# A change to a kernel

A Trainium2 kernel in raw Bass. Each change is traced through the code before it is run; then its result is given, and at the end why.

## The inputs

From the reference program:

~~~python
kernel_name = 'mk_seq_preln_d1_jaxref_r8_412ad1'
_drawn_inputs = setup_inputs
def setup_inputs(seed: int=0):
    np.random.seed(seed)
    _w = jnp.asarray
    def _L0_attn_setup():
        import jax, jax.numpy as jnp
        import numpy as np
        HIDDEN = 256
        N_HEADS = 16
        HEAD_DIM = HIDDEN // N_HEADS
        def rotate_half(x):
            x1, x2 = jnp.split(x, 2, axis=-1)
            return jnp.concatenate([-x2, x1], axis=-1)
        key = jax.random.key(seed)
        k0, k1, k2, k3, k4 = jax.random.split(key, 5)
        B, S = (1, 256)
        scale = 1.0 / np.sqrt(HIDDEN)
        return {'hidden_states': jax.random.normal(k0, (B, S, HIDDEN), dtype=jnp.float32), 'Wq': jax.random.normal(k1, (HIDDEN, HIDDEN), dtype=jnp.float32) * scale, 'Wk': jax.random.normal(k2, (HIDDEN, HIDDEN), dtype=jnp.float32) * scale, 'Wv': jax.random.normal(k3, (HIDDEN, HIDDEN), dtype=jnp.float32) * scale, 'Wo': jax.random.normal(k4, (HIDDEN, HIDDEN), dtype=jnp.float32) * scale, 'gate': jnp.zeros((1, N_HEADS, 1, 1), dtype=jnp.float32)}
    _L0_attn_in = _L0_attn_setup()
    def _L0_ffn_setup():
        import jax, jax.numpy as jnp
        import numpy as np
        B, S, H, F, E, K = (2, 128, 256, 688, 8, 2)
        key = jax.random.key(seed)
        k0, k1, k2, k3, k4 = jax.random.split(key, 5)
        x = jax.random.normal(k0, (B, S, H), dtype=jnp.float32)
        router_w = jax.random.normal(k1, (E, H), dtype=jnp.float32) * 0.02
        gate_w = jax.random.normal(k2, (E, F, H), dtype=jnp.float32) * 0.02
        up_w = jax.random.normal(k3, (E, F, H), dtype=jnp.float32) * 0.02
        down_w = jax.random.normal(k4, (E, H, F), dtype=jnp.float32) * 0.02
        return {'x': x, 'router_w': router_w, 'gate_w': gate_w, 'up_w': up_w, 'down_w': down_w}
    _L0_ffn_in = _L0_ffn_setup()
    _d = {'L0_attn_hidden_states': _L0_attn_in['hidden_states'], 'L0_attn_Wq': _L0_attn_in['Wq'], 'L0_attn_Wk': _L0_attn_in['Wk'], 'L0_attn_Wv': _L0_attn_in['Wv'], 'L0_attn_Wo': _L0_attn_in['Wo'], 'L0_attn_gate': _L0_attn_in['gate'], 'L0_ffn_router_w': _L0_ffn_in['router_w'], 'L0_ffn_gate_w': _L0_ffn_in['gate_w'], 'L0_ffn_up_w': _L0_ffn_in['up_w'], 'L0_ffn_down_w': _L0_ffn_in['down_w']}
    _x0 = _d['L0_attn_hidden_states']
    _d['L0_attn_hidden_states'] = jax.random.normal(jax.random.fold_in(jax.random.key(seed), 1), (1, 1024, 256), dtype=_x0.dtype)
    del _x0
    return _d
def setup_inputs(seed=0):
    import zlib
    import numpy as np
    out = dict(_drawn_inputs(seed))
    spreads = {'L0_attn_gate': (0.0, 0.8)}
    factors = {'L0_ffn_router_w': 3.276,
     'L0_ffn_gate_w': 2.879,
     'L0_ffn_up_w': 2.855,
     'L0_ffn_down_w': 2.86}
    for name, (base, spread) in spreads.items():
        noise = np.random.default_rng([zlib.crc32(name.encode()), seed]).standard_normal(out[name].shape)
        drawn = base * np.exp(spread * noise) if base else spread * noise
        out[name] = jnp.asarray(drawn.astype(out[name].dtype))
    for name, factor in factors.items():
        out[name] = (out[name] * factor).astype(out[name].dtype)
    return out
~~~

## The kernel

This version passes the check below. Parts that the changes do not touch are left out, as marked.

~~~python
import math
from contextlib import ExitStack
import concourse.bass as bass
from concourse import mybir
from concourse.alu_op_type import AluOpType as ALU
import numpy as np
ACT = mybir.ActivationFunctionType
F32, BF16, U32, I32 = mybir.dt.float32, mybir.dt.bfloat16, mybir.dt.uint32, mybir.dt.int32
AX = mybir.AxisListType
P = 128
T, H, NH = 1024, 256, 16
HD = H // NH
TT, HB = T // P, H // P
HALF = T // 2
# ... lines 15 to 20 stand in the diff
ENDS = 3
TILES = ([("A", e) for e in range(E - ENDS)]
         + [t for m in range(E // PER) for t in [("B", PER * m + j) for j in range(PER)] + [("M", m)]]
         + [("A", e) for e in range(E - ENDS, E)])
NT = len(TILES)
GATED = [t for t in range(NT) if TILES[t][0] != "M"]
ROWS_IN = sorted(range(NT), key=lambda t: t - PER - 0.5 if TILES[t][0] == "M" else t)
WIDE = P + UR
NHID = 5
DIRECT = NT - ENDS
# ... lines 31 to 33 left out
NSLOT = (E * T) + P
ROW = H + 3
EPS = 1e-5
NQ = NH // 4
UNITS = 2 * NQ
STEPS = 32
GROUPS = 6
QPART = [0, 0, 1, 1, 0, 2]
KPART = [0, 1, 0, 1, 2, 0]
# ... lines 43 to 46 left out
C_ID, C_MASK, C_TRI, C_LTI, C_J, C_IOTA = 0, 128, 256, 384, 448, 456
# ... lines 48 to 50 left out
C_LIST = C_TOK + TT
NCONST = C_LIST + E
def constants():
# ... lines 54 to 60 stand in the diff
    c[:, C_J:C_J + MORE] = CAP + np.arange(MORE) * P
    c[:, C_IOTA:C_IOTA + E] = e
    c[:, C_COUNT:C_COUNT + NMORE] = np.arange(NMORE)
    c[:, C_PAD] = T + p
    c[:, C_TOK:C_TOK + TT] = np.arange(TT) * P + p[:, None]
# ... lines 66 to 72 stand in the diff
        WORDS = 53200
        mem = ctx.enter_context(nc.sbuf_tensor("mem", [P, WORDS], F32))
        psum = ctx.enter_context(nc.psum_tensor("psum", [P, 8, 512], F32))
        def words(at, *shape, dt=F32, parts=P):
            n = int(np.prod(shape))
            v = mem[0:parts, at:at + (n if dt != BF16 else n // 2)]
            if dt != F32:
                v = v.bitcast(dt)
            names = "abcd"[:len(shape)]
            if len(shape) > 1:
                v = v.rearrange(f"p ({' '.join(names)}) -> p {' '.join(names)}",
                                **dict(zip(names, shape)))
            return v
        G = 0
# ... lines 87 to 93 left out
        wqkv = words(G + 6144, 3, HB, H)
        kT = words(G + 7680, HB, T)
        qT = words(G + 9728, HB, T)
        parts = words(G + 11776, 2, 3, HB, T, dt=BF16)
        tmp = words(G + 17920, 4, HALF)
# ... lines 99 to 105 left out
        osb = words(late, 2, HALF)
        combT = words(late + 1024, HB, HALF)
        xn2T = words(late + 1024, HB, HALF)
        A = E * HB * 2 * F
# ... lines 110 to 115 stand in the diff
        RESID_1 = [resid[:, 0, 1], resid[:, 1, 1], resid[:, 1, 0]]
        yt = words(A + 12288, NY + 1, H)
        hidT_more = words(A + 12288 + (NY + 1) * H, NHID - 3, len(FB), WIDE)
        assert (NY + 1) * H + (NHID - 3) * len(FB) * WIDE <= 4096
        tmp_odd = words(A + 14336, 4, HALF)
        exp_q = words(A + 14336, HB, T)
        at = [A + 16384]
# ... lines 123 to 137 left out
        xn2 = keep(4, K, ROW)
# ... lines 139 to 192 left out
        at[0] = b_v
# ... lines 194 to 196 left out
        act_g = keep(2, 3, WIDE)
        act_end = keep(WIDE)
# ... lines 199 to 205 stand in the diff
            return ctx.enter_context(nc.semaphore(name))
        x_in = [sem(f"x_in{i}") for i in range(4)]
        w_in = [sem(f"w_in{i}") for i in range(3)]
        rope_in, ident_in, const_in, gate_in, wo_in, router_in = (sem(n) for n in
# ... lines 210 to 222 stand in the diff
            ("neg_ready", "relu_ready", "nexp_ready", "feat_ready"))
        kft_ps, kft_ready, st_ps, st_ready, lin_ps, lin_ready = (sem(n) for n in
            ("kft_ps", "kft_ready", "st_ps", "st_ready", "lin_ps", "lin_ready"))
        gexp_ready = sem("gexp_ready")
        k0_in, k_in, q_in = sem("k0_in"), sem("k_in"), sem("q_in")
        sc_ps, max_ready, mhl_ready, mT_ready, mrow_in = (sem(n) for n in
            ("sc_ps", "max_ready", "mhl_ready", "mT_ready", "mrow_in"))
        sct_ps, exp_ready, av_ps, osb_ready, v_staged = (sem(n) for n in
            ("sct_ps", "exp_ready", "av_ps", "osb_ready", "v_staged"))
        oT_ps, oT_read = sem("oT_ps"), sem("oT_read")
        combT_ps, combT_ready, wo_ps, x2_ready, xn2_ready, xn2T_ps, xn2T_ready = (sem(n) for n in
            ("combT_ps", "combT_ready", "wo_ps", "x2_ready", "xn2_ready", "xn2T_ps", "xn2T_ready"))
        lg_ps, lg_read, top_ready, pexp_ready, chosen_ready, rank_ps = (sem(n) for n in
            ("lg_ps", "lg_read", "top_ready", "pexp_ready", "chosen_ready", "rank_ps"))
        slot_ready, more_ready = sem("slot_ready"), sem("more_ready")
        more_in, more_x_ps, more_x, more_gu, more_silu, more_hid, more_y, more_yt, more_taken, more_added, more_done = (
            sem(n) for n in ("more_in", "more_x_ps", "more_x", "more_gu", "more_silu", "more_hid",
# ... lines 240 to 246 stand in the diff
        y_ps, y_ready, y_added = sem("y_ps"), sem("y_ready"), sem("y_added")
        out_done = sem("out_done")
# ... lines 249 to 255 stand in the diff
        def attention(eng, steps):
            for t in range(PEEL):
                steps(0, t)
            with eng.Fori(0, NQ // 2) as i:
# ... lines 260 to 263 left out
        LW = P + 8
# ... lines 265 to 312 left out
        def loads(x):
# ... lines 314 to 319 stand in the diff
            kind, e = TILES[t]
            if kind != "M":
                return [GATED.index(t)]
            return [GATED.index(TILES.index(("B", n))) for n in experts(t)]
# ... lines 324 to 340 left out
        def _(sp):
# ... lines 342 to 345 left out
            sp.dma_start(const[:, P:], const_d[:, P:]).then_inc(const_in, 16)
# ... lines 347 to 409 stand in the diff
                max_rows(u + 1, (u + 1) % 4)
            for u in (UNITS - 2, UNITS - 1):
# ... lines 412 to 416 left out
            def load_xg(x):
                kind, e = TILES[ROWS_IN[x]]
                if kind == "M":
                    for j in range(PER):
                        row = (PER * e + j) * T + 2 * P
                        sp.dma_start(xg[UR * j:UR * j + UR, x % 2], xg_d[row:row + UR, :]).then_inc(xg_in[x % 2], 16)
                else:
                    row = e * T + (P if kind == "B" else 0)
                    sp.dma_start(xg[:, x % 2], xg_d[row:row + P, :]).then_inc(xg_in[x % 2], 16)
            start_sum(0)
            sp.dma_start(sum_d[T:], x[:, 0]).then_inc(sum_init, 16)
            sp.wait_ge(v_staged, UNITS)
# ... lines 429 to 438 left out
            def copy_out():
                sp.dma_start(out_v.rearrange("(p n) h -> p (n h)", p=P),
                             sum_d[0:T].rearrange("(p n) h -> p (n h)", p=P)).then_inc(out_done, 16)
# ... lines 442 to 448 left out
            with sp.If(some):
                sp.wait_ge(more_again, 16 * ENDS)
                with sp.Fori(0, NMORE) as i:
                    with sp.If_lt(sp.to_reg(i), more):
                        row = sp.value_load(row_i[0:1, bass.ts(i, 1)], min_val=0, max_val=E * T)
                        sp.dma_start(xg[:, 0], xg_d[bass.ds(row, P), :]).then_inc(more_in, 16)
                        e = sp.value_load(ex_i[0:1, bass.ts(i, 1)], min_val=0, max_val=E - 1)
                        for to, src in gate_up_pieces(gu[:, 0], gu_d[:, bass.ds(e, 1)].rearrange("p o b f -> p (o b) f")):
                            sp.dma_start(to, src).then_inc(more_in, 16)
# ... lines 458 to 462 left out
        def _(pool):
# ... lines 464 to 468 left out
            pool.memset(max_ones[:, NQ * T:], MINUS_ONES).then_inc(ones_set, 1)
# ... lines 470 to 473 left out
            for g in range(4):
                reciprocal_root(slice(2 * g, 2 * g + 2), g + 1)
            def stage_v(u, sl, qd):
# ... lines 477 to 482 stand in the diff
            pool.wait_ge(relu_ready, 1)
            pool.wait_ge(nexp_ready, 1)
            nc.gpsimd.tensor_tensor(kfeat, relu, exp_k, ALU.add).then_inc(feat_ready, 1)
            pool.wait_ge(relu_ready, 2)
            pool.wait_ge(nexp_ready, 2)
            nc.gpsimd.tensor_tensor(qfeat, qfeat, exp_q, ALU.add).then_inc(feat_ready, 1)
            c = cols(1)
            pool.wait_ge(hi_ready[2], 1)
            pool.wait_ge(feat_ready, 1)
            nc.gpsimd.tensor_tensor(resid_3, qT[:, :, c], parts[:, 1, 0, :, c], ALU.subtract).then_inc(res_ready[2], 1)
            pool.wait_ge(mid_ready[2], 1)
            nc.gpsimd.tensor_tensor(parts[:, 1, 2, :, c], resid_3, parts[:, 1, 1, :, c],
                                    ALU.subtract).then_inc(lo_ready[2], 1)
            for i, (lo, hi) in enumerate(((0, 8), (8, 16))):
                pool.wait_ge(lin_inv, 1)
                src, g = lin_raw[:, lo:hi], slice(lo, hi)
                nc.gpsimd.tensor_tensor(lin_g[:, g].rearrange("p (n b) h -> p n (b h)", b=HB),
                                        lin_r[:, g].rearrange("p (n b) h -> p n (b h)", b=HB),
                                        gate.unsqueeze(1).to_broadcast([P, (hi - lo) // HB, NH]),
                                        ALU.mult).then_inc(pool_step, 1)
                pool.wait_ge(pool_step, i + 1)
                nc.gpsimd.tensor_tensor(lin.rearrange("p n (b h c) -> p (n b) h c", b=HB, c=HD)[:, g],
# ... lines 505 to 538 stand in the diff
                for n in range(4):
                    for k in range(K):
                        pool.indirect_dma_start(
                            out=xg_d, out_offset=bass.IndirectOffsetOnAxis(ap=slot[:, hf, k, n:n + 1], axis=0),
                            in_=xn2[:, n, k], in_offset=None).then_inc(scattered[hf], 16)
# ... lines 544 to 547 left out
            for u in (UNITS - 2, UNITS - 1):
                pool.wait_ge(av_ps, 8 * (u - 1))
# ... lines 550 to 553 left out
            pool.wait_ge(xg_filled, 16 * (E + 1))
            scatter(0)
            load_gate_up(NQ + 2)
            def load_down(chunks):
                for c in chunks:
                    pool.dma_start(dn[0:FB[c], c], dn_d[FO[c]:FO[c] + FB[c]]).then_inc(dn_in, 16)
            def add_rows(t, k, to, done):
                pool.indirect_dma_start(
                    out=to, out_offset=bass.IndirectOffsetOnAxis(ap=token_y[:, t, k:k + 1], axis=0),
                    in_=yt[:, t % NY if t < NT else NY], in_offset=None, compute_op=ALU.add).then_inc(done, 16)
            def add_y(t):
# ... lines 565 to 569 left out
                for k in range(K if shared(t) else 1):
                    if k:
                        pool.wait_ge(y_added, 16 * adds(t) - 16)
                    add_rows(t, k, sum_d if t < DIRECT else out_v, y_added)
# ... lines 574 to 579 stand in the diff
            pool.wait_ge(lg_ps, 2)
            for to, src in gate_up_pieces(gu[:, E - 1], gu_d[:, E - 1]):
                pool.dma_start(to, src).then_inc(gu_in, 16)
# ... lines 583 to 589 left out
            with pool.If(some):
                pool.wait_ge(y_added, 16 * adds(NT - 1))
                for t in range(DIRECT, NT):
                    if t > DIRECT:
                        pool.wait_ge(more_again, 16 * (t - DIRECT))
# ... lines 595 to 601 left out
        def _(act):
            act.dma_start(wqkv[:, 0], w_d[:, 0]).then_inc(w_in[0], 16)
            act.dma_start(gate, gate_d.to_broadcast([P, NH])).then_inc(gate_in, 16)
            act.wait_ge(x_in[3], 16)
            act.dma_start(rope, rope_d).then_inc(rope_in, 16)
# ... lines 607 to 612 stand in the diff
                    nc.scalar.copy(xnT[:, b, cols(hf)], psum[:, 2 * hf + b]).then_inc(xnT_ready, 1)
            def hi_part(i, b):
                w, hf = QK_IDX[i]
                return nc.scalar.copy(parts[:, w, 0, b, cols(hf)], (kT, qT)[w][:, b, cols(hf)])
# ... lines 617 to 619 left out
            def v_copy(j):
                act.wait_ge(v_ps, j + 1)
                nc.scalar.copy(v[:, 2 * j:2 * j + 2, :, 0:P],
                               psum[:, 4 + j].rearrange("p (n b c) -> p n b c", n=2, b=HB)).then_inc(v_ready, 1)
            for i in range(3):
                act.wait_ge(rope_0, i + 1)
                hi_part(i, 0).then_inc(hi_ready[0], 1)
# ... lines 627 to 657 stand in the diff
                act.wait_ge(lin_ps, j + 1)
                g0, m = LIN[j][0], len(LIN[j])
                nc.scalar.copy(lin_raw[:, g0:g0 + m],
                               psum[:, LIN_BANK[j], 0:m * LW].rearrange("p (g c) -> p g c", g=m)).then_inc(lin_ready, 1)
            def turned_copy(hf, n):
                if n < 2:
                    act.wait_ge(combT_ps, 2 * hf + n + 1)
                    nc.scalar.copy(combT[:, n], psum[:, bank(hf, n)]).then_inc(combT_ready, 1)
                else:
                    act.wait_ge(xn2T_ps, 2 * hf + n - 1)
                    nc.scalar.copy(xn2T[:, n - 2], psum[:, bank(hf, n + 2)]).then_inc(xn2T_ready, 1)
            def osb_copy(u, par):
                act.wait_ge(av_ps, 8 * u + 8)
                act.wait_ge(lin_scaled, 2)
                nc.scalar.copy(osb[:, par], psum[:, 6]).then_inc(osb_ready, 1)
            def steps(i, t):
                u, r, n = place(i, t)
                if t % 4 == 0 and t >= 8:
                    act.wait_ge(av_ps, 16 * i + t // 4 - 1)
                act.wait_ge(sct_ps, n + 1)
                nc.scalar.activation(prob[:, t % 8], psum[:, score_bank(n, t)], ACT.Exp,
                                     scale=HD ** -0.5).then_inc(exp_ready, 1)
                if r == 3 and t > 3:
                    osb_copy(u - 1, (t // STEPS - 1) % 2)
                if isinstance(n, int) and n in POST:
# ... lines 683 to 688 stand in the diff
            def silu(half, n):
                m = 3 - half
                ins = nc.scalar.activation(act_g[:, half, 0:m, 0:n], psum[:, 2 * half, 0:m * n].rearrange("p (c t) -> p c t", c=m),
# ... lines 692 to 698 left out
            def tile_silu(g):
                for half in range(2):
                    act.wait_ge(gu_ps, 2 * g + half + 1)
                    silu(half, wide(g)).then_inc(silu_ready, 1)
# ... lines 703 to 712 left out
            tile_weigh(0)
# ... lines 714 to 720 stand in the diff
            some = act.value_load(more_i[0:1, 0:1], min_val=0, max_val=1)
            more = act.value_load(more_i[0:1, 1:2], min_val=0, max_val=NMORE)
            with act.If(some):
                with act.Fori(0, NMORE) as i:
# ... lines 725 to 731 left out
        def _(dve):
# ... lines 733 to 738 left out
            def spreads(lo, hi):
# ... lines 740 to 742 left out
                V.tensor_scalar(rstd[:, lo:hi], mv[:, lo:hi, 1], EPS, None, ALU.add).then_inc(var_ready, 1)
            def normalise(i):
                dve.wait_ge(rstd_ready, i + 1)
                for n in (2 * i, 2 * i + 1):
                    V.tensor_scalar(xn[:, n], x[:, n], mv[:, n, 0:1], rstd[:, n:n + 1],
                                    ALU.subtract, ALU.mult).then_inc(xn_ready, 1)
            V.memset(max_ones[:, 0:NQ * T], MINUS_ONES).then_inc(kst_set, 1)
# ... lines 750 to 764 left out
            V.tensor_copy(xn2[:, 0, 0, H + 1:H + 2], const[:, C_PAD:C_PAD + 1]).then_inc(xg_set, 1)
            dve.wait_ge(gexp_ready, 1)
            link(V.tensor_scalar(gate_1, gate_e, 1.0, None, ALU.add))
            link(V.reciprocal(gate, gate_1))
            link(V.tensor_tensor(omg, gate, gate_e, ALU.mult))
            dve.wait_ge(rope_in, 16)
# ... lines 771 to 777 stand in the diff
            def rotated(i, b):
                w, hf = QK_IDX[i]
                m = (tmp, tmp_odd)[i % 2]
                return V.tensor_tensor((kT, qT)[w][:, b, cols(hf)], m[:, 2 * b], m[:, 2 * b + 1],
                                       ALU.add if b else ALU.subtract)
# ... lines 783 to 827 stand in the diff
                if s % 2:
                    dve.wait_ge(sc_ps, pair + 1)
                    V.tensor_reduce(mx[:, par, k:k + 1], banks(2 * (k % 2), 2), AX.X, ALU.max).then_inc(max_ready, 1)
                if s == STEPS - 1:
# ... lines 832 to 834 left out
                    V.tensor_tensor(mhl[:, 1], mx[:, par], mhl[:, 0], ALU.subtract).then_inc(mhl_ready, 1)
# ... lines 836 to 838 left out
            def mask_state():
                dve.wait_ge(st_ps, 4)
                src = psum[:, 4, 0:HB * LW].rearrange("p (b c) -> p b c", b=HB)
# ... lines 842 to 849 left out
            def mix(u, qd, hf):
                o = psum[:, 7].rearrange("p (b j c) -> p b j c", b=4, j=4)
                dve.wait_ge(oT_ps, u + 1)
                V.reciprocal(den_r, o[:, :, :, HD]).then_inc(oT_read, 1)
                dve.wait_ge(oT_read, 4 * u + 1)
                om = omg.rearrange("p (q j) -> p q j", q=NQ)[:, qd]
                V.tensor_tensor(den_g, den_r, om.unsqueeze(1).to_broadcast([P, 4, 4]), ALU.mult).then_inc(oT_read, 1)
# ... lines 857 to 862 left out
                src = lin[:, 4 * hf:4 * hf + 4].rearrange("p n (q c) -> p q n c", q=NQ)[:, qd]
# ... lines 864 to 963 left out
            def xgT_copy(x):
# ... lines 965 to 972 left out
                if kind == "B":
                    j = e % PER
                    dve.wait_ge(xgT_ready, ROWS_IN.index(TILES.index(("M", e // PER))) + 1)
                    V.tensor_copy(xgT[:, par, :, P:], xgT_m[:, :, UR * j:UR * j + UR])
                turned_x(par).then_inc(xgT_ready, 1)
            def times(half, slot, n):
# ... lines 979 to 981 left out
                if half:
                    ins = V.tensor_tensor(hidT(slot)[0:FB[5], 5, 0:n], act_end[0:FB[5], 0:n],
                                          psum[FB[5]:, 2, 2 * n:3 * n], ALU.mult)
                return ins
            def hidden(g):
                for half in range(2):
# ... lines 988 to 993 stand in the diff
                dve.wait_ge(xgT_ready, x + 1)
# ... lines 995 to 1076 left out
        def _(pe):
            def mm(*a, **k):
                return nc.tensor.matmul(*a, **k)
            pe.wait_ge(ident_in, 16)
            for hf in range(2):
                pe.wait_ge(xn_ready, 4 * hf + 4)
                for b in range(HB):
                    for n in range(4):
                        ins = nc.tensor.transpose(psum[:, 2 * hf + b, n * P:(n + 1) * P],
                                                  xn[:, 4 * hf + n, b * P:(b + 1) * P], ident)
# ... lines 1087 to 1103 stand in the diff
                    ins = mm(psum[:, 4 + n // 2, (n % 2) * H:(n % 2 + 1) * H], xnT[:, b, n * P:(n + 1) * P],
# ... lines 1105 to 1110 stand in the diff
                for n in range(4):
                    ins = nc.tensor.transpose(psum[:, 4 + 2 * b + g, n * P:(n + 1) * P],
                                              kfeat[:, b, (4 * g + n) * P:(4 * g + n + 1) * P], ident)
                ins.then_inc(kft_ps, 1)
            def lin_state(b, g):
                pe.wait_ge(kft_ready, 2 * b + g + 1)
                pe.wait_ge(ones_set, 2)
                for n in range(4 * g, 4 * g + 4):
                    ins = mm(psum[:, 4, b * LW:(b + 1) * LW], kfeat_tok[:, n, b * P:(b + 1) * P], v[:, n, b],
                             start=(n == 0), stop=(n == TT - 1))
                ins.then_inc(st_ps, 1)
# ... lines 1122 to 1132 left out
            def score(i, t):
                u, s, _ = place(i, t)
# ... lines 1135 to 1137 left out
                if s == 0:
                    pe.wait_ge(q_in, 16 * GROUPS * (u + 1))
# ... lines 1140 to 1194 left out
            def post(hf, f, k):
# ... lines 1196 to 1216 left out
                if f == "xn2T":
                    b = k - 2
                    pe.wait_ge(xn2_ready, 8 * hf + 4)
                    if not hf:
                        pe.wait_ge(xn2T_ready, 1) if b else pe.wait_ge(oT_read, 4 * (NQ + 1))
# ... lines 1222 to 1233 left out
                if f == "rank":
# ... lines 1235 to 1243 left out
                    for n in range(4):
                        ins = mm(o, ones_b, chosen[:, 4 * hf + n], start=(n == 0), stop=(n == 3))
# ... lines 1246 to 1258 stand in the diff
            pe.wait_ge(ones_set, 3)
            def steps(i, t):
# ... lines 1261 to 1272 left out
                if isinstance(n, int) and n == FIRST_X:
                    pe.wait_ge(oT_read, 4 * (UNITS - 1))
# ... lines 1275 to 1284 left out
            def gate_up(g, half, ups=(0, 1)):
                e = TILES[GATED[g]][1]
                if half == 0 and 0 in ups:
                    pe.wait_ge(xgT_ready, ROWS_IN.index(GATED[g]) + 1)
                    pe.wait_ge(gu_in, 48 * needs(g))
                if g and 0 in ups:
                    pe.wait_ge(hid_ready, 2 * g + half - 1)
# ... lines 1292 to 1295 left out
            def turned(par, to):
# ... lines 1297 to 1299 left out
            def turn_x(x):
                pe.wait_ge(xg_in[x % 2], 16 * loads(x))
                if x:
# ... lines 1303 to 1309 stand in the diff
                                 stop=(c == len(FB) - 1), skip_group_check=len(es) > 1)
                return ins
            def down(t):
# ... lines 1313 to 1316 left out
                products(4 + t % 2, [g % NHID for g in gs], experts(t),
                         slice(P, WIDE) if shared(t) else slice(0, P)).then_inc(y_ps, 1)
# ... lines 1319 to 1338 left out
            gate_up(2, 1)
# ... lines 1340 to 1345 stand in the diff
            for g in range(3, len(GATED)):
                for half in range(2):
                    gate_up(g, half)
# ... lines 1349 to 1355 stand in the diff
            some = pe.value_load(more_i[0:1, 0:1], min_val=0, max_val=1)
            more = pe.value_load(more_i[0:1, 1:2], min_val=0, max_val=NMORE)
            with pe.If(some):
                with pe.Fori(0, NMORE) as i:
                    with pe.If_lt(pe.to_reg(i), more):
                        e = pe.value_load(ex_i[0:1, bass.ts(i, 1)], min_val=0, max_val=E - 1)
                        pe.wait_ge(more_in, 64 * i + 64)
                        turned(0, 7).then_inc(more_x_ps, 1)
# ... lines 1364 to 1369 left out
                        products(4 + NT % 2, [0], (e,), slice(0, P)).then_inc(more_y, 1)
# ... lines 1371 to 1395 left out
~~~

## The check

Each version is built for the chip and then run in the instruction-level simulator with its race detector on. The run must end, and the outputs must be finite and agree with the reference within bounds. A version can fail by a data race, a semaphore race, a deadlock, NaN or inf, wrong values, a read of memory that it has not written, or a refusal by the build. The simulator fills memory that was never written with NaN and refuses most reads of bytes that still belong to an earlier tile.

## Change 1, to the kernel above

~~~diff
--- before.py
+++ after.py
@@ -15,6 +15,7 @@
 E, F, K = 8, 688, 2
 FB = [P, P, P, P, 112, 64]
 FO = [sum(FB[:i]) for i in range(len(FB))]
+FK = FB[:5] + [96]
 UR = 32
 PER = P // UR
 CAP = 2 * P + UR
@@ -54,7 +55,7 @@
     c = np.zeros((P, NCONST), np.float32)
     p = np.arange(P)
     c[:, C_ID:C_ID + P] = np.eye(P)
-    c[:, C_MASK:C_MASK + P] = p[:, None] // HD == p[None] // HD
+    c[:, C_MASK:C_MASK + P] = (p // (4 * HD) * 4 + p % 4)[:, None] == p[None] // HD
     c[:, C_TRI:C_TRI + P] = p[:, None] < p[None]
     e = np.arange(E)
     c[:, C_LTI:C_LTI + E * E] = (e[None] <= e[:, None]).reshape(-1)
@@ -66,7 +67,8 @@
     c[:, C_LIST:C_LIST + E] = e * T
     inv_freq = np.float32(1) / np.float32(10000) ** (np.arange(0, H, 2, dtype=np.float32) / np.float32(H))
     angle = inv_freq[:, None] * np.arange(T, dtype=np.float32)[None]
-    return c, np.stack([np.cos(angle), np.sin(angle)], 1).astype(np.float32)
+    turned = p.reshape(-1, 4, HD).transpose(0, 2, 1).reshape(-1)
+    return c, np.stack([np.cos(angle), np.sin(angle)], 1).astype(np.float32)[turned]
 def block_kernel(nc, x_d, w_d, rope_d, const_d, gate_d, router_d, gu_d, dn_d, out_d):
     ctx = ExitStack()
     with ctx:
@@ -110,6 +112,7 @@
         dn = words(A, len(FB), E, H)
         kst = words(A, NQ, 4, T, dt=BF16)
         qst = words(A + 8192, 4, 4, HALF, dt=BF16)
+        w_turned = words(A + 11264, 2, HB, H)
         max_ones = mem[SROWS:SROWS + 2, A:A + 2 * NQ * T]
         prob = words(A + 12288, 8, HALF)
         resid = words(A + 12288, 2, HB, HALF)
@@ -199,7 +202,6 @@
         hidT_first = keep(3, len(FB), WIDE)
         assert at[0] <= b_end, at[0] - b_end
         ident = const[:, C_ID:C_ID + P]
-        parts_d = nc.dram_tensor("parts_d", [2, 3, H, T], BF16).ap()
         xg_d = nc.dram_tensor("xg_d", [NSLOT, ROW], F32).ap()
         sum_d = nc.dram_tensor("sum_d", [T + P, H], F32).ap()
         def sem(name):
@@ -210,13 +212,13 @@
             ("rope_in", "ident_in", "const_in", "gate_in", "wo_in", "router_in"))
         ones_set, kst_set, xg_set, xg_filled = (sem(n) for n in ("ones_set", "kst_set", "xg_set", "xg_filled"))
         dve_step = sem("dve_step")
+        w_turned_ready = sem("w_turned_ready")
         var_ready, rstd_ready, xn_ready, xnT_ps, xnT_ready = (sem(n) for n in
             ("var_ready", "rstd_ready", "xn_ready", "xnT_ps", "xnT_ready"))
-        qk_ps, rope_mul, rope_0, rope_1 = sem("qk_ps"), sem("rope_mul"), sem("rope_0"), sem("rope_1")
+        qk_ps, rope_mul, rope_0, rope_k1, rope_q1 = (sem(n) for n in
+            ("qk_ps", "rope_mul", "rope_0", "rope_k1", "rope_q1"))
         hi_ready, res_ready, mid_ready, lo_ready = ([sem(f"{n}{b}") for b in range(3)] for n in
             ("hi_ready", "res_ready", "mid_ready", "lo_ready"))
-        part_out = [[sem(f"part_out{i}_{s}") for s in range(3)] for i in range(4)]
-        part_out_1 = [sem(f"part_out_1_{i}") for i in range(3)]
         lin_inv, lin_scaled, pool_step = sem("lin_inv"), sem("lin_scaled"), sem("pool_step")
         v_ps, v_ready = sem("v_ps"), sem("v_ready")
         neg_ready, relu_ready, nexp_ready, feat_ready = (sem(n) for n in
@@ -240,7 +242,7 @@
                              "more_y", "more_yt", "more_taken", "more_added", "more_done"))
         more_again = sem("more_again")
         sum_init, scattered = sem("sum_init"), [sem("scattered0"), sem("scattered1")]
-        gu_in, dn_in = sem("gu_in"), sem("dn_in")
+        gu_in, dn_in, dn_set = sem("gu_in"), sem("dn_in"), sem("dn_set")
         xg_in = [sem("xg_in0"), sem("xg_in1")]
         xgT_ps, xgT_ready, gu_ps, silu_ready, hid_ready = (sem(n) for n in
             ("xgT_ps", "xgT_ready", "gu_ps", "silu_ready", "hid_ready"))
@@ -249,7 +251,6 @@
         QK_IDX = [(0, 0), (0, 1), (1, 0), (1, 1)]
         out_v = out_d.rearrange("o n h -> (o n) h")
         x_v = x_d.rearrange("o (n p) h -> p (o n) h", p=P)
-        pv = parts_d.rearrange("w s (b p) t -> w s p b t", p=P)
         banks = lambda i, n: psum[:, i:i + n, :].rearrange("p b c -> p (b c)")
         cols = lambda hf: slice(hf * HALF, (hf + 1) * HALF)
         ALL = STEPS * UNITS
@@ -314,6 +315,10 @@
             return sum(PER if shared(ROWS_IN[n]) else 1 for n in range(x % 2, x + 1, 2))
         def hidT(slot):
             return hidT_first[:, slot] if slot < 3 else hidT_more[:, slot - 3]
+        def downs(g):
+            last = GATED.index(DIRECT - 2)
+            start = GATED[g - 1] if g - 1 != last else DIRECT
+            return range(start, GATED[g] if g != last else DIRECT)
         def wide(g):
             return WIDE if TILES[GATED[g]][0] == "B" else P
         def hidden_of(t):
@@ -347,63 +352,47 @@
             sp.dma_start(wqkv[:, 1], w_d[:, 1]).then_inc(w_in[1], 16)
             sp.dma_start(wo, w_d[:, 3]).then_inc(wo_in, 16)
             sp.dma_start(router, router_d).then_inc(router_in, 16)
-            def parts_out(i):
-                w, hf = QK_IDX[i]
-                b = 0 if i < 3 else slice(0, HB)
-                for s, ready in enumerate((hi_ready, mid_ready, lo_ready)):
-                    if i < 3:
-                        sp.wait_ge(ready[0], i + 1)
-                    else:
-                        sp.wait_ge(ready[2], 1)
-                    sp.dma_start(pv[w, s][:, b, cols(hf)], parts[:, w, s, b, cols(hf)]).then_inc(part_out[i][s], 16)
-            def parts_out_1(i):
-                w, hf = QK_IDX[i]
-                for s, ready in enumerate((hi_ready, mid_ready, lo_ready)):
-                    sp.wait_ge(ready[1], i + 1)
-                    sp.dma_start(pv[w, s][:, 1, cols(hf)], parts[:, w, s, 1, cols(hf)]).then_inc(part_out_1[i], 16)
-            def k_stack(qd, done):
+            def quad_rows(w, part, qd, c):
+                p = qd % 2 * 4 * HD
+                return parts[p:p + 4 * HD, w, part, qd // 2, c]
+            def k_group(g, qd, c, done):
+                sp.dma_start(kst[g * HD:(g + 1) * HD, qd, :, c], quad_rows(0, KPART[g], qd, c)).then_inc(done, 16)
+            def q_group(g, qd, hf, sl):
+                sp.dma_start(qst[g * HD:(g + 1) * HD, sl], quad_rows(1, QPART[g], qd, cols(hf))).then_inc(q_in, 16)
+            def first_stacks(i):
+                for part, ready in enumerate((hi_ready, mid_ready, lo_ready)):
+                    sp.wait_ge(ready[0], i + 1)
+                    for g in range(GROUPS):
+                        if i < 2 and KPART[g] == part:
+                            k_group(g, 0, cols(i), k0_in)
+                        if i == 2 and QPART[g] == part:
+                            q_group(g, 0, 0, 0)
+            def k_stack(qd):
                 for g in range(GROUPS):
-                    src = parts_d[0, KPART[g]].rearrange("(q j r) t -> q r j t", j=4, r=HD)[qd]
-                    sp.dma_start(kst[g * HD:(g + 1) * HD, qd], src).then_inc(done, 16)
-            def q_stack(qd, hf, sl, groups=range(GROUPS)):
-                for g in groups:
-                    src = parts_d[1, QPART[g]].rearrange("(q j r) t -> q r j t", j=4, r=HD)[qd]
-                    sp.dma_start(qst[g * HD:(g + 1) * HD, sl], src[:, :, cols(hf)]).then_inc(q_in, 16)
+                    k_group(g, qd, slice(0, T), k_in)
+            def q_stack(qd, hf, sl):
+                for g in range(GROUPS):
+                    q_group(g, qd, hf, sl)
             def max_rows(u, sl):
                 sp.wait_ge(mT_ready, u + 1)
                 dst = qst[SROWS:SROWS + 2, sl].rearrange("p j (k b q) -> p (j k) b q", b=4, q=32)
                 for b in range(4):
                     sp.dma_start(dst[:, :, b], mT[32 * b:32 * b + 32]).then_inc(mrow_in, 16)
-            parts_out(0)
-            parts_out(1)
-            for i in range(2):
-                for s in range(3):
-                    sp.wait_ge(part_out[i][s], 16)
-            k_stack(0, k0_in)
-            parts_out(2)
-            for s in range(3):
-                sp.wait_ge(part_out[2][s], 16)
-                q_stack(0, 0, 0, [g for g in range(GROUPS) if QPART[g] == s])
             def stacks(qd):
+                k_stack(qd)
                 sp.wait_ge(k_in, 16 * GROUPS * qd)
                 sp.wait_ge(q_in, 16 * GROUPS * qd)
                 q_stack(qd, 0, qd)
-            k_stack(1, k_in)
+            for i in range(3):
+                first_stacks(i)
             stacks(1)
-            for i in range(3):
-                parts_out_1(i)
-            for i in range(3):
-                sp.wait_ge(part_out_1[i], 48)
-            k_stack(2, k_in)
+            sp.wait_ge(lo_ready[1], 3)
+            stacks(2)
             max_rows(0, 0)
-            stacks(2)
-            k_stack(3, k_in)
             stacks(3)
-            parts_out(3)
-            for s in range(3):
-                sp.wait_ge(part_out[3][s], 16)
+            sp.wait_ge(lo_ready[2], 1)
             max_rows(1, 1)
-            with sp.Fori(1, NQ + 1) as u:
+            for u in range(1, NQ + 1):
                 sp.wait_ge(exp_ready, STEPS * u)
                 sp.wait_ge(q_in, 16 * GROUPS * (u + 3))
                 q_stack(u - 1, 1, (u + 3) % 4)
@@ -477,6 +466,28 @@
                 c = qd % 2 * 4 * HD
                 src = v[:, :, qd // 2, c:c + 4 * HD].rearrange("p n (j c) -> p n j c", c=HD)
                 nc.gpsimd.tensor_copy(vst[:, sl, :, :, 0:HD], src).then_inc(v_staged, 1)
+            def fill(lo, hi):
+                pool.dma_start(xg_d[lo:hi].rearrange("(n p) h -> p n h", p=P),
+                               xn2[:, 0, 0:1].to_broadcast([P, (hi - lo) // P, ROW])).then_inc(xg_filled, 16)
+            pool.wait_ge(xg_set, 1)
+            for e in range(3):
+                fill(e * T, (e + 1) * T)
+            for i in (2, 3):
+                w, hf = QK_IDX[i]
+                m = (tmp, tmp_odd)[i % 2]
+                pool.wait_ge(rope_mul, i + 1)
+                nc.gpsimd.tensor_tensor(qT[:, 1, cols(hf)], m[:, 2], m[:, 3], ALU.add).then_inc(rope_q1, 1)
+            pool.wait_ge(lo_ready[0], 2)
+            for i in range(3):
+                w, hf = QK_IDX[i]
+                pool.wait_ge(hi_ready[1], i + 1)
+                nc.gpsimd.tensor_tensor(RESID_1[i], (kT, qT)[w][:, 1, cols(hf)], parts[:, w, 0, 1, cols(hf)],
+                                        ALU.subtract).then_inc(res_ready[1], 1)
+            for i in range(3):
+                w, hf = QK_IDX[i]
+                pool.wait_ge(mid_ready[1], i + 1)
+                nc.gpsimd.tensor_tensor(parts[:, w, 2, 1, cols(hf)], RESID_1[i], parts[:, w, 1, 1, cols(hf)],
+                                        ALU.subtract).then_inc(lo_ready[1], 1)
             pool.wait_ge(v_ready, 4)
             stage_v(0, 0, 0)
             stage_v(1, 1, 1)
@@ -505,34 +516,22 @@
                                         src[:, :, 0:P].rearrange("p g (h c) -> p g h c", c=HD),
                                         lin_g[:, g].unsqueeze(3).to_broadcast([P, hi - lo, 8, HD]),
                                         ALU.mult).then_inc(lin_scaled, 1)
-            pool.wait_ge(xg_set, 1)
             pool.wait_ge(lin_ps, len(LIN))
-            for i in range(4):
-                for s in range(3):
-                    pool.wait_ge(part_out[i][s], 16)
-            for i in range(3):
-                pool.wait_ge(part_out_1[i], 48)
-            def fill(lo, hi):
-                pool.dma_start(xg_d[lo:hi].rearrange("(n p) h -> p n h", p=P),
-                               xn2[:, 0, 0:1].to_broadcast([P, (hi - lo) // P, ROW])).then_inc(xg_filled, 16)
             def load_gate_up(e):
                 pool.wait_ge(mrow_in, 64 * (e + 2))
+                if e == NQ:
+                    pool.wait_ge(q_in, 16 * GROUPS * UNITS)
                 for to, src in gate_up_pieces(gu[:, e], gu_d[:, e]):
                     pool.dma_start(to, src).then_inc(gu_in, 16)
-            for e in range(E):
-                for m in range(2):
-                    pool.wait_ge(av_ps, 4 * (e - e % 2) + 2 * (e % 2) + m + 1)
-                    if m == 0:
-                        fill(e * T, (e + 1) * T)
-                    elif e % 2:
-                        load_gate_up(e // 2)
-                        if e == E - 1:
-                            fill(E * T, NSLOT)
-                if e in (2, 4, 6):
-                    u = e // 2 + 1
-                    stage_v(u, u % 2, u % NQ)
-            pool.wait_ge(av_ps, 8 * NQ)
-            stage_v(NQ + 1, (NQ + 1) % 2, 1)
+            FILLS = [(3, 4), (5,), (6,), (7,)]
+            for u in range(NQ):
+                load_gate_up(u)
+                for e in FILLS[u]:
+                    fill(e * T, (e + 1) * T)
+                if u == NQ - 1:
+                    fill(E * T, NSLOT)
+                pool.wait_ge(av_ps, 8 * u + 8)
+                stage_v(u + 2, u % 2, (u + 2) % NQ)
             load_gate_up(NQ)
             def scatter(hf):
                 pool.wait_ge(slot_ready, hf + 1)
@@ -574,6 +573,8 @@
             pool.wait_ge(sct_ps, LAST)
             load_down((0, 1, 2, 4))
             pool.wait_ge(sct_ps, ALL)
+            pool.memset(dn[FB[5]:FK[5], 5], 0.0).then_inc(dn_set, 1)
+            pool.wait_ge(dn_set, 1)
             load_down((3, 5))
             reciprocal_root(slice(4, 8), 6)
             second_exp(1)
@@ -607,6 +608,10 @@
             act.dma_start(wqkv[:, 2], w_d[:, 2]).then_inc(w_in[2], 16)
             act.wait_ge(gate_in, 16)
             nc.scalar.activation(gate_e, gate, ACT.Exp, scale=-1.0).then_inc(gexp_ready, 1)
+            for w in range(2):
+                act.wait_ge(w_in[w], 16)
+                nc.scalar.copy(w_turned[:, w].rearrange("p b (q r j) -> p (b q) j r", r=HD, j=4),
+                               wqkv[:, w].rearrange("p b (q j r) -> p (b q) j r", j=4, r=HD)).then_inc(w_turned_ready, 1)
             for hf in range(2):
                 for b in range(HB):
                     act.wait_ge(xnT_ps, 2 * hf + b + 1)
@@ -627,31 +632,32 @@
                 act.wait_ge(res_ready[0], i + 1)
                 mid_part(i, 0, resid[:, i % 2, 0]).then_inc(mid_ready[0], 1)
             for i in range(3):
-                act.wait_ge(rope_1, i + 1)
+                act.wait_ge(rope_q1, 1) if i == 2 else act.wait_ge(rope_k1, i + 1)
                 hi_part(i, 1).then_inc(hi_ready[1], 1)
-            v_copy(0)
-            v_copy(1)
+                if i:
+                    v_copy(i - 1)
             act.wait_ge(rope_mul, 4)
             nc.scalar.activation(relu, kT, ACT.Relu).then_inc(relu_ready, 1)
             for i in range(3):
                 act.wait_ge(res_ready[1], i + 1)
                 mid_part(i, 1, RESID_1[i]).then_inc(mid_ready[1], 1)
-            v_copy(2)
-            v_copy(3)
             nc.scalar.activation(exp_k, kT, ACT.Relu, scale=-1.0).then_inc(neg_ready, 1)
             act.wait_ge(neg_ready, 1)
             nc.scalar.activation(exp_k, exp_k, ACT.Exp, scale=-1.0).then_inc(nexp_ready, 1)
-            act.wait_ge(rope_1, 4)
+            v_copy(2)
+            v_copy(3)
+            act.wait_ge(rope_0, 4)
+            act.wait_ge(rope_q1, 2)
             nc.scalar.activation(qfeat, qT, ACT.Relu).then_inc(relu_ready, 1)
             nc.scalar.activation(exp_q, qT, ACT.Relu, scale=-1.0).then_inc(neg_ready, 1)
             act.wait_ge(neg_ready, 2)
             nc.scalar.activation(exp_q, exp_q, ACT.Exp, scale=-1.0).then_inc(nexp_ready, 1)
-            hi_part(3, slice(0, HB)).then_inc(hi_ready[2], 1)
             for i in range(4):
                 b, g = i // 2, i % 2
                 act.wait_ge(kft_ps, i + 1)
                 nc.scalar.copy(kfeat_tok[:, 4 * g:4 * g + 4, b * P:(b + 1) * P],
                                psum[:, 4 + i].rearrange("p (n c) -> p n c", n=4)).then_inc(kft_ready, 1)
+            hi_part(3, slice(0, HB)).then_inc(hi_ready[2], 1)
             act.wait_ge(res_ready[2], 1)
             mid_part(3, slice(0, HB), resid_3).then_inc(mid_ready[2], 1)
             for j in range(len(LIN)):
@@ -683,6 +689,7 @@
                     hf, f, k = POST[n]
                     if f == "copy":
                         turned_copy(hf, k)
+            act.wait_ge(lo_ready[1], 3)
             attention(act, steps)
             osb_copy(UNITS - 1, 1)
             turned_copy(1, 1)
@@ -714,7 +721,7 @@
             tile_weigh(1)
             for g in range(3, len(GATED)):
                 tile_silu(g)
-                for t in range(GATED[g - 1], GATED[g]):
+                for t in downs(g):
                     tile_weigh(t)
             tile_weigh(NT - 1)
             act.wait_ge(more_ready, 2)
@@ -771,7 +778,7 @@
             def turns(i, b):
                 m, p = (tmp, tmp_odd)[i % 2], 4 + 2 * (i % 2)
                 if i >= 2:
-                    dve.wait_ge((rope_0, rope_1)[b], i - 1)
+                    dve.wait_ge((rope_0, rope_k1)[b], i - 1)
                 c = cols(QK_IDX[i][1])
                 V.tensor_tensor(m[:, 2 * b], psum[:, p + b], rope[:, 0, c], ALU.mult)
                 return V.tensor_tensor(m[:, 2 * b + 1], psum[:, p + 1 - b], rope[:, 1, c], ALU.mult)
@@ -783,45 +790,39 @@
             def first_turn(i):
                 dve.wait_ge(qk_ps, i + 1)
                 link(turns(i, 0))
-            def rest(i, b):
+            def rest(i):
                 w, hf = QK_IDX[i]
-                dve.wait_ge(hi_ready[b], i + 1)
-                V.tensor_tensor(resid[:, i % 2, 0] if b == 0 else RESID_1[i], (kT, qT)[w][:, b, cols(hf)],
-                                parts[:, w, 0, b, cols(hf)], ALU.subtract).then_inc(res_ready[b], 1)
-            def low_part(i, b):
+                dve.wait_ge(hi_ready[0], i + 1)
+                V.tensor_tensor(resid[:, i % 2, 0], (kT, qT)[w][:, 0, cols(hf)], parts[:, w, 0, 0, cols(hf)],
+                                ALU.subtract).then_inc(res_ready[0], 1)
+            def low_part(i):
                 w, hf = QK_IDX[i]
-                dve.wait_ge(mid_ready[b], i + 1)
-                V.tensor_tensor(parts[:, w, 2, b, cols(hf)], resid[:, i % 2, 0] if b == 0 else RESID_1[i],
-                                parts[:, w, 1, b, cols(hf)], ALU.subtract).then_inc(lo_ready[b], 1)
+                dve.wait_ge(mid_ready[0], i + 1)
+                V.tensor_tensor(parts[:, w, 2, 0, cols(hf)], resid[:, i % 2, 0], parts[:, w, 1, 0, cols(hf)],
+                                ALU.subtract).then_inc(lo_ready[0], 1)
             def other(i):
                 dve.wait_ge(rope_mul, i + 1)
-                rotated(i, 1).then_inc(rope_1, 1)
+                rotated(i, 1).then_inc(rope_k1, 1)
             first_turn(0)
             rotated(0, 0).then_inc(rope_0, 1)
             turns(0, 1).then_inc(rope_mul, 1)
-            rest(0, 0)
+            rest(0)
             first_turn(1)
-            low_part(0, 0)
+            low_part(0)
             rotated(1, 0).then_inc(rope_0, 1)
             turns(1, 1).then_inc(rope_mul, 1)
-            rest(1, 0)
+            rest(1)
             first_turn(2)
-            low_part(1, 0)
+            low_part(1)
             rotated(2, 0).then_inc(rope_0, 1)
             other(0)
-            rest(2, 0)
+            rest(2)
             turns(2, 1).then_inc(rope_mul, 1)
-            low_part(2, 0)
+            low_part(2)
             other(1)
-            other(2)
             first_turn(3)
             rotated(3, 0).then_inc(rope_0, 1)
             turns(3, 1).then_inc(rope_mul, 1)
-            other(3)
-            for i in range(3):
-                rest(i, 1)
-            for i in range(3):
-                low_part(i, 1)
             def score_side(i, t):
                 u, s, _ = place(i, t)
                 par, k, pair = t // STEPS % 2, s // 2, STEPS * i + t // 2
@@ -988,6 +989,8 @@
                     dve.wait_ge(silu_ready, 2 * g + half + 1)
                     if half == 0 and g >= NHID:
                         dve.wait_ge(y_ps, last_use(g - NHID) + 1)
+                    if half == 0 and g < NHID:
+                        V.memset(hidT(g)[FB[5]:FK[5], 5], 0.0)
                     times(half, g % NHID, wide(g)).then_inc(hid_ready, 1)
             def take_meta(x):
                 t = ROWS_IN[x]
@@ -1087,17 +1090,16 @@
                     ins.then_inc(xnT_ps, 1)
             for i, (w, hf) in enumerate(QK_IDX):
                 pe.wait_ge(xnT_ready, 2 * hf + 2)
-                pe.wait_ge(w_in[w], 16)
+                pe.wait_ge(w_turned_ready, w + 1)
                 if i >= 2:
                     pe.wait_ge(rope_mul, i - 1)
                 for o in range(HB):
                     for b in range(HB):
-                        ins = mm(psum[:, 4 + 2 * (i % 2) + o], wqkv[:, w, b, o * P:(o + 1) * P],
+                        ins = mm(psum[:, 4 + 2 * (i % 2) + o], w_turned[:, w, b, o * P:(o + 1) * P],
                                  xnT[:, b, cols(hf)], start=(b == 0), stop=(b == HB - 1))
                 ins.then_inc(qk_ps, 1)
             pe.wait_ge(w_in[2], 16)
-            pe.wait_ge(xnT_ready, 4)
-            for n in range(TT):
+            def values(n):
                 if n % 4 == 0:
                     pe.wait_ge(rope_mul, 3 + n // 4)
                 for b in range(HB):
@@ -1105,6 +1107,8 @@
                              wqkv[:, 2, b], start=(b == 0), stop=(b == HB - 1))
                 if n % 2:
                     ins.then_inc(v_ps, 1)
+            for n in range(4):
+                values(n)
             def lin_turn(b, g):
                 pe.wait_ge(feat_ready, 1)
                 pe.wait_ge(v_ready, 4)
@@ -1246,13 +1250,15 @@
                     ins.then_inc(rank_ps, 1)
             pe.wait_ge(kst_set, 1)
             pe.wait_ge(ones_set, 4)
-            pe.wait_ge(k0_in, 16 * GROUPS)
+            pe.wait_ge(k0_in, 2 * 16 * GROUPS)
             for s in range(LEAD):
                 score(0, s)
-                if s in (17, 19, 21, 23):
-                    lin_turn((s - 17) // 4, (s - 17) // 2 % 2)
-                if s in (25, 27, 29, 31):
-                    lin_state((s - 25) // 4, (s - 25) // 2 % 2)
+                if s in (3, 5, 7, 9):
+                    values(4 + (s - 3) // 2)
+                if s in (23, 24, 25, 26):
+                    lin_turn((s - 23) // 2, (s - 23) % 2)
+                if s in (31, 32, 33, 34):
+                    lin_state((s - 31) // 2, (s - 31) % 2)
                 if s in LIN_STEP:
                     lin_out(LIN_STEP.index(s))
             pe.wait_ge(lin_ready, 2)
@@ -1303,7 +1309,7 @@
                     pe.wait_ge(xgT_ready, x)
                 turned(x % 2, 6 if shared(ROWS_IN[x]) else 7).then_inc(xgT_ps, 1)
             def products(to, slots, es, r):
-                for c, n in enumerate(FB):
+                for c, n in enumerate(FK):
                     for j, e in enumerate(es):
                         o = slice(0, P) if len(es) == 1 else slice(UR * j, UR * j + UR)
                         ins = mm(psum[o, to, 0:H], hidT(slots[j])[0:n, c, r], dn[0:n, c, e], start=(c == 0),
@@ -1340,6 +1346,7 @@
             post(1, "rank", 0)
             turn_x(3)
             pe.wait_ge(dn_in, 16 * len(FB))
+            pe.wait_ge(dn_set, 1)
             pe.wait_ge(x2_ready, 4)
             down(0)
             down(1)
@@ -1349,7 +1356,7 @@
                 if g + 1 < len(GATED):
                     for n in rows_behind(g):
                         turn_x(n)
-                for t in range(GATED[g - 1], GATED[g]):
+                for t in downs(g):
                     down(t)
             down(NT - 1)
             pe.wait_ge(more_ready, 2)
~~~

### Trace

1. Hunks in order.
 - `FK` with last chunk 96; mask rows and rope rows permuted.
 - `w_turned` at A+11264, 1024 words; `parts_d` dropped; semaphores `w_turned_ready`, `rope_k1`, `rope_q1`, `dn_set`; helper `downs`.
 - SP: SBUF-to-SBUF stacks, and `Fori` becomes a Python loop.
 - Pool: early fills, rope for q block 1, residual and low parts of block 1, a new fill/load/stage loop, a `dn` memset.
 - ACT: weight permutation, reordered `v_copy` and `hi_part(3)`, a wait on `lo_ready[1]`, `downs`.
 - DVE: block 1 work removed, `hidT` memset.
 - PE: reads `w_turned`, splits `values`, moves the `lin_turn`/`lin_state` steps, uses `FK` and `downs`.

2. Permutation. ACT writes `w_turned` column (q r j) from `wqkv` column (q j r). (b q) merges, since b steps 256 = 4·64. So kT partition p holds quad p//64, r = p%64//4, head p%4. `turned` gives q·64 + j·16 + r, the same map. Both blocks share it, so block 0 still pairs with block 1 in the rotation. The mask row head is p//64·4 + p%4, and v columns keep p//16. State rows and qfeat rows permute alike. Values are consistent.

3. Stack DMA. Source is `parts[p:p+64, w, part, qd//2, c]`, partitions r·4+j. Destination is `kst[g*16:(g+1)*16, qd, :, c]`, order r, j, t. Flat order agrees. Are unequal shapes legal? `max_rows` already sends a two-partition destination from 32 source partitions in flat order, and no later SBUF dimension steps partitions here.

4. Stack counts. `first_stacks(0)` and `(1)` give 12 DMAs on `k0_in`: 192 = `2 * 16 * GROUPS`. q gets 96. `stacks(1)`: k_in 96, then q_in ≥ 96, then 192. `stacks(2)`: 192 and 192; `stacks(3)`: 288 and 288, leaving q_in 384. Loop u=1 waits 384, u=4 waits 672; the final value is 768. Each wait needs everything issued so far, so no partial increments satisfy one. Sources: block 0 needs `lo_ready[0]` 1 to 3, block 1 needs `lo_ready[1]` 3, the second q half needs `lo_ready[2]` 1; all are waited for.

5. Does `w_turned` collide with qst? qst spans A+8192 to A+12288 at 1024 words a slot, so `w_turned` is exactly slot 3. `q_stack(3, 0, 3)` writes it after `lo_ready[1]` 3. Pool reaches that only after `rope_mul` 4, which DVE signals after `qk_ps` 4, the last PE read. `max_ones` covers only A to A+8192. Ordered.

6. Rope. `turns(2,1)` overwrites tmp after `rope_k1` 1; `turns(3,1)` overwrites tmp_odd after `rope_k1` 2. Pool reads i=2 after `rope_mul` 3 and i=3 after 4. exp_q overwrites tmp_odd after `rope_q1` 2 and `rope_0` 4. Readers of the whole qT wait on both blocks. Closed.

7. Residuals. `RESID_1[2]` is `resid[:, 1, 0]`, also used by i=1 of block 0. Pool waits `lo_ready[0]` 2 first, so DVE has finished with it. `low_part(2)` reads `resid[:, 0, 0]` before `rope_mul` 4, which ACT waits for. ACT prob writes follow the new `act.wait_ge(lo_ready[1], 3)`. Closed.

8. `values`. n=0..3 write banks 4 and 5 after `rope_mul` 3; n=4..7 write 6 and 7 after 4. They now run at s = 3, 5, 7, 9. Pool's kfeat write still follows `v_ready` 4. ACT's exp_k write now precedes `v_copy(2)`; the placement of exp_k and relu is in left-out lines. Were exp_k over xnT or `wqkv[:, 2]` it would race, but no printed line shows that.

9. Cycle hunt at the start. ACT `v_copy(0)` needs `v_ps` 1, from PE after `rope_mul` 3, which DVE reaches with `rope_k1` 1 of its own. ACT i=2 needs `rope_q1` 1, from Pool after `xg_set` and `rope_mul` 3. ACT `hi_part(3)` needs kft_ps 4 at s=26, and those scores need only quad 0 and earlier work. No cycle. `lin_state` ends at s=34; LEAD, LIN_STEP and the placement of `mask_state` are left out, so whether they lie late enough is not printed.

10. Banks for lin: `lin_turn` uses 4 to 7 after `v_ready` 4. `lin_state` writes bank 4 after `kft_ready` 1, when its copy out is complete. Closed.

11. Pool loop. Fills: 3 + 2+1+1+1 + 1 = 9, matching `16 * (E + 1)`. `stage_v(2, 0, 2)` follows av_ps 8, unit 0 done; the last is `stage_v(5, 1, 1)` after 32. `load_gate_up(3)` waits mrow_in 320, i.e. max_rows(4), which needs exp_ready 96; unit 2 was staged at u=0. No cycle. The removed part_out waits protected `parts`, words 11776 up. gu[4] starts at 11008, and its load waits q_in 768; SP issued the last q stacks after k_in 288 and, through `exp_ready`, after PE's wait for k0_in, so all source reads have ended. gu[2] and gu[3] cover kT and qT, whose readers precede `nexp_ready` 2 and `hi_ready[2]`.

12. `FK`. The dn memset covers partitions 64 to 95 of chunk 5, words A+10240 on, over qst slots 2 and 3, after sct_ps ALL. PE waits dn_set. hidT rows 64 to 95 are zeroed for g = 0..4, all five slots, before the `hid_ready` increment on the same FIFO engine. `times` writes only 0:64 afterwards, so the zeros survive, including on the overflow path through slot 0.

13. `downs`. NT=18, DIRECT=15, and tile 13 is gated index 12. g=12 gives 12, 13, 14; g=13 gives none; g=14 gives 15. Every tile occurs once. Down 13 and 14 need hidden 12, whose gate_up was just issued; ACT weighs in the same order after tile_silu(12). No cycle shows.

14. Weighing. Printed lines close every new alias and count. The riskiest new access is `w_turned` inside qst slot 3, closed by `sp.wait_ge(lo_ready[1], 3)` through `rope_mul` 4. Residual risk is the unseen placement of exp_k and of the lin steps. The forecast is a pass.

Verdict before the run: it passes the check (chance of passing: 77 in 100).

### Result

The version passed the check. It also gave the right result on a Trainium2 chip.

## Why change 1 passed

A near version failed with a data race:

~~~text
RaceCondition: Serialization hazard (Pool instruction with Q7 core 0 writing SBUF partitions 64-79 then Pool instruction with Q7 core 4 writing SBUF partitions 64-79): the earlier instruction is Pool instruction #83 and engine Pool is only synchronized with Pool instructions through #67 when the current instruction issues; two Q7 cores both reading, or both writing, the same 16 SBUF partitions at the same time can corrupt data and hang the Pool engine (seen on trn2 hardware). Make the Pool engine wait for the earlier instruction's completion before it issues the current one.
Earlier instruction:
[cut]
~~~

From that version to this one:

~~~diff
--- before.py
+++ after.py
@@ -575,4 +575,5 @@
             pool.wait_ge(sct_ps, ALL)
             pool.memset(dn[FB[5]:FK[5], 5], 0.0).then_inc(dn_set, 1)
+            pool.wait_ge(dn_set, 1)
             load_down((3, 5))
             reciprocal_root(slice(4, 8), 6)
~~~

The easiest place to break is the new Pool memset, `pool.memset(dn[FB[5]:FK[5], 5], 0.0)`. `FB[5]` is 64 and `FK[5]` is 96, so its operand starts at partition 64. Q7 cores count from that start: core 0 writes 64-79 and core 1 writes 80-95. In a later Pool compute instruction starting at partition 0, core 4 owns 64-79.

Two lines carry the order: `.then_inc(dn_set, 1)` and, directly after it, `pool.wait_ge(dn_set, 1)`. Pool therefore issues nothing further until the memset has completed.

The near version lacks only that wait. Its message names core 0, then core 4, both writing 64-79, with Pool synchronized only through #67 while the earlier instruction is #83. The earlier one fits the memset. The later one is likely the first compute instruction of `reciprocal_root(slice(4, 8), 6)`, whose body is left out; the message as printed does not name it.

The DMA data does not overlap the memset: `load_down` fills `dn[0:FB[c], c]`, which for chunk 5 is rows 0-63. PE's `pe.wait_ge(dn_set, 1)` protects only PE's read.

The Trainium skill's GPSIMD page says consecutive Pool instructions are no barrier between Q7 cores. That page describes stale reads; the rule for two cores both writing the same 16 partitions comes from the message. The near version on a chip: not run.

The trace in hindsight. The forecast was right, but no step reached the place that decides it. Step 12 treats the memset and closes it with "PE waits dn_set"; it never names `pool.wait_ge(dn_set, 1)` on Pool or the Q7 cores. Step 11 is false in "gu[2] and gu[3] cover kT and qT": by its own start of gu[4] at 11008, qT (9728 to 11776) runs 768 words into gu[4]. It is also false that the readers of qT precede `hi_ready[2]`: Pool's subtraction into `resid_3` reads qT after `pool.wait_ge(hi_ready[2], 1)`, and what orders the loads after it is Pool's own later `pool.wait_ge(mid_ready[2], 1)`. Steps 8 and 9 leave the placement of exp_k, LEAD and LIN_STEP open on left-out lines; the pass settles both for the simulator. The counts in steps 4, 5 and 13 recount correctly.

To carry over. When a change adds a Pool compute instruction whose operand starts at a partition other than 0, check that a wait on Pool itself for its completion, or an explicit drain of Pool, comes before the next Pool compute instruction in which another Q7 core accesses the same 16 partitions, both reading or both writing; a wait on the consuming engine does not do this.
